# Hand-over from attention to the FFN: filler matmuls on the tensor engine and a new order for the weight-transpose evacuation on the scalar engine

A Trainium2 kernel in raw Bass, reviewed for correctness before it was run.

## The reference

~~~python
import numpy as np
import jax
import jax.numpy as jnp
def _softmax(x, axis=-1):
    return jax.nn.softmax(x, axis=axis)
def _gelu(x):
    return jax.nn.gelu(x, approximate=True)
def _silu(x):
    return jax.nn.silu(x)
def _sigmoid(x):
    return jax.nn.sigmoid(x)
def _layernorm(x, axis=-1, eps=1e-05):
    m = jnp.mean(x, axis=axis, keepdims=True)
    v = jnp.var(x, axis=axis, keepdims=True)
    return (x - m) / jnp.sqrt(v + eps)
def _scatter_add(tgt, idx, src, axis=0):
    return tgt.at[idx].add(src)
def _segment_sum(src, seg, n):
    return jax.ops.segment_sum(src, seg, n)
kernel_name = 'mk_xattn_ffn_d1_seqx_r2_ae0200'
def setup_inputs(seed: int=0):
    np.random.seed(seed)
    _w = jnp.asarray
    def _rec_inputs():
        import jax
        import jax.numpy as jnp
        _rk = jax.random.key(seed)
        x = 7.22e-05 + 1 * jax.random.normal(jax.random.fold_in(_rk, 1), (8, 1024, 1024), jnp.float32)
        _lenS = 1024 - jax.random.randint(jax.random.fold_in(_rk, 7), (8,), 0, max(1, 1024 // 4) + 1, jnp.int32)
        _lenS2 = 64 - jax.random.randint(jax.random.fold_in(_rk, 8), (8,), 0, max(1, 64 // 4) + 1, jnp.int32)
        _ctx_512P = jax.random.normal(jax.random.fold_in(_rk, 11), (8, 16, 256), jnp.float32)
        _ctx_512c = jax.random.dirichlet(jax.random.fold_in(_rk, 511), 0.3 * jnp.ones((16,), jnp.float32), (8, 64))
        _ctx_512t = jnp.einsum('bsk,bkd->bsd', _ctx_512c, _ctx_512P)
        _ctx_512t = _ctx_512t * jax.lax.rsqrt(jnp.mean(jnp.square(_ctx_512t)) + 1e-12) * 0.953939
        ctx_512 = -0.000514642 + 1.00011 * (_ctx_512t + 0.3 * jax.random.normal(jax.random.fold_in(_rk, 611), (8, 64, 256), jnp.float32))
        return (x, ctx_512)
    x, ctx_512 = _rec_inputs()
    def _L0_xattn_setup():
        import jax, jax.numpy as jnp
        import numpy as np
        B, S, H, NH, L = (2, 1024, 1024, 16, 256)
        HD = H // NH
        key = jax.random.key(seed)
        k1, k2, k3, k4, k5 = jax.random.split(key, 5)
        scale = 0.02
        return {'q': jax.random.normal(k1, (B, S, H), dtype=jnp.float32), 'latent_kv': jax.random.normal(k2, (B, S, L), dtype=jnp.float32), 'Wq': jax.random.normal(k3, (H, H), dtype=jnp.float32) * scale, 'Wkv_expand': jax.random.normal(k4, (2 * H, L), dtype=jnp.float32) * scale, 'Wout': jax.random.normal(k5, (H, H), dtype=jnp.float32) * scale}
    _L0_xattn_all = _L0_xattn_setup()
    _L0_xattn_in = {k: v for k, v in _L0_xattn_all.items() if k in ('Wq', 'Wkv_expand', 'Wout')}
    del _L0_xattn_all
    def _L0_ffn_setup():
        import jax, jax.numpy as jnp
        import numpy as np
        E4M3_MAX = 448.0
        def _quant_e4m3(t):
            amax = jnp.max(jnp.abs(t)).astype(jnp.float32)
            scale = jnp.maximum(amax / E4M3_MAX, 1e-12)
            fp8 = (t.astype(jnp.float32) / scale).astype(jnp.float8_e4m3fn)
            return (fp8, scale)
        def _scaled_mm(a_fp8, b_fp8, sa, sb):
            acc = jnp.matmul(a_fp8.astype(jnp.float32), b_fp8.astype(jnp.float32))
            return (acc * (sa * sb)).astype(jnp.bfloat16)
        key = jax.random.key(seed)
        k1, k2 = jax.random.split(key)
        x = jax.random.normal(k1, (4, 1024, 1024), dtype=jnp.bfloat16)
        weight = (jax.random.normal(k2, (1024, 1024), dtype=jnp.bfloat16) * 0.02).astype(jnp.bfloat16)
        return {'x': x, 'weight': weight}
    _L0_ffn_all = _L0_ffn_setup()
    _L0_ffn_in = {k: v for k, v in _L0_ffn_all.items() if k in ('weight',)}
    del _L0_ffn_all
    return {'x': x, 'ctx_512': ctx_512, 'L0_xattn_Wq': _L0_xattn_in['Wq'], 'L0_xattn_Wkv_expand': _L0_xattn_in['Wkv_expand'], 'L0_xattn_Wout': _L0_xattn_in['Wout'], 'L0_ffn_weight': _L0_ffn_in['weight']}
def reference(x, ctx_512, L0_xattn_Wq, L0_xattn_Wkv_expand, L0_xattn_Wout, L0_ffn_weight):
    import jax
    import jax.numpy as jnp
    def _L0_xattn_ref(q, latent_kv, Wq, Wkv_expand, Wout):
        import jax, jax.numpy as jnp
        import numpy as np
        B, S, H, NH, L = (2, 1024, 1024, 16, 256)
        HD = H // NH
        b, sq, _ = q.shape
        sk = latent_kv.shape[1]
        qp = q @ Wq.T
        kv = latent_kv @ Wkv_expand.T
        k, v = jnp.split(kv, 2, axis=-1)
        qh = qp.reshape(b, sq, NH, HD).transpose(0, 2, 1, 3)
        kh = k.reshape(b, sk, NH, HD).transpose(0, 2, 1, 3)
        vh = v.reshape(b, sk, NH, HD).transpose(0, 2, 1, 3)
        inv_sqrt_d = 1.0 / jnp.sqrt(jnp.float32(HD))
        scores = jnp.einsum('bhqd,bhkd->bhqk', qh, kh) * inv_sqrt_d
        causal = jnp.tril(jnp.ones((sq, sk), dtype=bool))
        scores = jnp.where(causal, scores, jnp.finfo(scores.dtype).min)
        attn = jax.nn.softmax(scores, axis=-1)
        out = jnp.einsum('bhqk,bhkd->bhqd', attn, vh)
        out = out.transpose(0, 2, 1, 3).reshape(b, sq, H)
        return out @ Wout.T
    def _L0_ffn_ref(x, weight):
        import jax, jax.numpy as jnp
        import numpy as np
        E4M3_MAX = 448.0
        def _quant_e4m3(t):
            amax = jnp.max(jnp.abs(t)).astype(jnp.float32)
            scale = jnp.maximum(amax / E4M3_MAX, 1e-12)
            fp8 = (t.astype(jnp.float32) / scale).astype(jnp.float8_e4m3fn)
            return (fp8, scale)
        def _scaled_mm(a_fp8, b_fp8, sa, sb):
            acc = jnp.matmul(a_fp8.astype(jnp.float32), b_fp8.astype(jnp.float32))
            return (acc * (sa * sb)).astype(jnp.bfloat16)
        w_fp8, w_scale = _quant_e4m3(weight)
        x2d = x.reshape(-1, x.shape[-1])
        x_fp8, x_scale = _quant_e4m3(x2d)
        out2d = _scaled_mm(x_fp8, w_fp8.T, x_scale, w_scale)
        return out2d.reshape(*x.shape[:-1], out2d.shape[-1])
    x = x + _L0_xattn_ref(_layernorm(x, axis=-1), ctx_512, L0_xattn_Wq, L0_xattn_Wkv_expand, L0_xattn_Wout)
    x = x + _L0_ffn_ref(_layernorm(x, axis=-1), L0_ffn_weight)
    return x
_drawn_inputs = setup_inputs
def setup_inputs(seed=0):
    import zlib
    import numpy as np
    out = dict(_drawn_inputs(seed))
    spreads = {}
    factors = {'L0_xattn_Wq': 4.578}
    for name, (base, spread) in spreads.items():
        noise = np.random.default_rng([zlib.crc32(name.encode()), seed]).standard_normal(out[name].shape)
        drawn = base * np.exp(spread * noise) if base else spread * noise
        out[name] = jnp.asarray(drawn.astype(out[name].dtype))
    for name, factor in factors.items():
        out[name] = (out[name] * factor).astype(out[name].dtype)
    return out
~~~

## The kernel before

This version passed the check below.

Parts that the change does not touch are left out, as marked.

~~~python
from contextlib import ExitStack
import concourse.bass as bass
from concourse import mybir
F32 = mybir.dt.float32
F16 = mybir.dt.float16
BF16 = mybir.dt.bfloat16
U32 = mybir.dt.uint32
ALU = mybir.AluOpType
ACT = mybir.ActivationFunctionType
AX = mybir.AxisListType
ROWS_MAX = bass.bass_isa.ReduceOp.max
P = 128
HD = 64
LN_EPS = 1e-5
E4M3_MAX = 448.0
AMAX_TO = 2.0 ** 13
M_SCALE = 2.0 ** -20
N_SCALE = 2.0 ** -14
XN_SCALE = 2.0 ** 10
P_SCALE = 2.0 ** 14
KV_TO = 2.0 ** 14
AMAX_FLOOR = 2.0 ** -40
ROUND_SHIFT = 2.0 ** 20
ROUND_UNDER = 2.0 ** 20 - 4.0
ROUND_UNDER = 2.0 ** 20 - 4.0
ROUND_LEAST = 1.5 * 2.0 ** 14
EXPONENT_BITS = 0x7F800000
HALF_BIT = 0x00400000
MASKED = -3.0e38
def xattn_ffn_kernel(nc, x, ctx, Wq, Wkv, Wout, Wffn, out):
    B, S, H = x.shape
    SK, L = ctx.shape[1:]
    NH = H // HD
    NP = NH // 2
    CT = H // P
    LT = L // P
    TB = S // P
    T = B * TB
    KEYS = B * SK
    HALF = 512
    REST = SK - 1
    RH = NH // 2 * REST
    assert SK == HD and NP == CT and KEYS == HALF and TB == 8
    x_rows = x.rearrange("b s h -> (b s) h")
    out_rows = out.rearrange("b s h -> (b s) h")
    with ExitStack() as scope:
        def sb(name, shape, dt):
            return scope.enter_context(nc.sbuf_tensor(name, shape, dt))
        def sem(name):
            return scope.enter_context(nc.semaphore(name))
        x1_dram = nc.dram_tensor("x1_scratch", [T * P, H], F32, kind="Internal").ap()
        kv_dram = nc.dram_tensor("kv_scratch", [2, P, 2 * NP, KEYS], F16, kind="Internal").ap()
# ... lines 53 to 57 left out
        v_rows = sb("v_rows", [P, 2, NP, SK], F16)
        w8_raw = sb("w8_raw", [P, CT, H], BF16)
        tile_space = sb("tile_space", [P, 13, H], F32)
        xa = [tile_space[:, i, :] for i in (0, 1)]
# ... lines 62 to 77 left out
        ident = sb("ident", [P, P], F32)
        ident_bf = sb("ident_bf", [P, P], BF16)
        ident_half = sb("ident_half", [P, P], F16)
        causal = sb("causal", [P, SK], F32)
# ... lines 82 to 110 left out
        ps_all = scope.enter_context(nc.psum_tensor("ps_all", [P, 4 * H], F32))
        ps_s, ps_o, ps_x, ps_p = (ps_all[:, i * H:(i + 1) * H] for i in range(4))
        def flat(t):
            return t[:].rearrange("p a b c -> p (a b c)")
# ... lines 115 to 119 left out
        wkv_t = wo_t[:, 1].rearrange("p j c -> p (j c)").bitcast(F32).rearrange("p (a q) -> p a q", a=LT)
        w8_flat = w8_raw[:].rearrange("p j c -> p (j c)").bitcast(F16)
        k_split = [w8_flat[:, i:i + 4096].rearrange("p (j k) -> p j k", k=KEYS) for i in (0, 4096)]
        V_SLOTS = (9, 10, 11, 2)
# ... lines 124 to 127 left out
        PEAK_PS = [ps_p[:, 0:2 * P], ps_s[:, 0:P], ps_o[:, 0:P], ps_o[:, 0:P]]
        unread = [tile_space[:, i, :] for i in (12, 7)]
        NG = 2 * NP
        EVEN, ODD = slice(0, HD), slice(HD, P)
# ... lines 132 to 188 left out
        dev_ready = sem("dev_ready")
        x1_done = sem("x1_done")
        x1_stored = [sem("x1_stored0"), sem("x1_stored1")]
        var1_ready = sem("var1_ready")
        rstd1_ready = sem("rstd1_ready")
        got_w8 = sem("got_w8")
        w_amax_part = sem("w_amax_part")
        w_amax_rows = sem("w_amax_rows")
        w_amax_turned = sem("w_amax_turned")
        w_scale_made = sem("w_scale_made")
        w_quot = sem("w_quot")
        w_value = sem("w_value")
        w_magnitude = sem("w_magnitude")
        x_amax_rows = sem("x_amax_rows")
        x_amax_turned = sem("x_amax_turned")
        o_part = sem("o_part")
        last_p_turned = sem("last_p_turned")
        last_p_ready = sem("last_p_ready")
        end_step = sem("end_step")
        w8_ready = sem("w8_ready")
        w8_full = sem("w8_full")
        w8_read = sem("w8_read")
        quant_ready = sem("quant_ready")
        a_done = sem("a_done")
        got_x1 = [sem(f"got_x1_{i}") for i in range(16)]
        u_ready = sem("u_ready")
        v_ready = sem("v_ready")
        v_first = sem("v_first")
        y_half = sem("y_half")
        y_part = sem("y_part")
        end_sum = sem("end_sum")
        r_ready = sem("r_ready")
        r_full = sem("r_full")
        rt_ready = sem("rt_ready")
        rows_turned = [sem(f"rows_turned{k}") for k in range(4)]
        y_full = sem("y_full")
        y_ready = sem("y_ready")
        sum_ready = sem("sum_ready")
        out_stored = [sem(f"out_stored{i}") for i in range(16)]
        w8_t = wo_t[:, 0].bitcast(BF16)
        w8_ps = [to[:, i:i + HALF].bitcast(BF16) for i in (0, HALF) for to in (ps_p, ps_x)]
        last_p_ps = [to[:, 0:HALF].bitcast(F16) for to in (ps_x, ps_p)]
        LAST_COLS = (slice(0, HALF), slice(HALF, HALF + HALF // 2), slice(HALF + HALF // 2, H))
        LAST_PS = (ps_s, ps_s, ps_o)
        W8_EARLY = 2
        X2 = 16
        x2_m = flat(m_buf).bitcast(F32).rearrange("p (i h) -> p i h", h=H)
        x2 = [x2_m[:, i, :] for i in range(8)] + [tile_space[:, i, :] for i in range(8)]
        flat_n = flat(n_buf)
        v_t, a_t = ([flat_n[:, i * 2048:(i + 1) * 2048].bitcast(F32) for i in (k, k + 1)] for k in (0, 2))
        r_t = [tile_space[:, 10, :].bitcast(BF16)[:, i * H:(i + 1) * H] for i in (0, 1)]
        rt_t = [tile_space[:, 11, :].bitcast(BF16)[:, i * H:(i + 1) * H] for i in (0, 1)]
        y_t = [tile_space[:, 12, :].bitcast(BF16)[:, i * H:(i + 1) * H] for i in (0, 1)]
        rows_buf, turned_buf = (wq_stack[:].rearrange("p h c -> p (h c)")[:, i:i + 4 * H].bitcast(BF16)
                                .rearrange("p (k c) -> p k c", k=4) for i in (0, 4 * H))
        def tile_of(n, parity):
            return n if isinstance(n, int) and n < 2 else n + 1 if parity == 0 else n - 1
        y_ps = [ps_all[:, 0:H], ps_all[:, HALF:HALF + H]]
        r_ps = ps_all[:, 3 * HALF:4 * HALF].bitcast(BF16)
        u_ps = [ps_x, ps_p]
        ORDER0 = "soxsoxposxpos"
        SLOTS0 = [(ps_s, ps_o, ps_x, ps_p)["soxp".index(k)] for k in ORDER0]
        EARLIER0 = [max((m for m in range(n) if ORDER0[m] == ORDER0[n]), default=None) for n in range(13)]
        KV_USES = (3, 4, 5, 6, 9, 10, 11, 12)
        PEAKS_AT = 2
        WOUT_PS = [(ps_o, ps_p, ps_x)[i] for i in (0, 1, 2, 0, 1, 2, 1, 0)]
        WOUT_AT = {1: 3, 2: 4, 3: 5, 4: 6, 5: 7}
        FIRST_PAIR_AT, SECOND_PAIR_AT = 6, 8
        def is_step(tt, n):
            return isinstance(tt, int) and tt == n
        QUAD = CT // 2
        grow_ps = [ps_p, ps_x]
        AMAX_AT = {(1, 2): (0, 1), (1, 3): (2, 3), (1, 4): (4, 5), (1, 5): (6, 7)}
        QUANT_AT = {(3 + a // 2, 2 + a % 2 * 2): a for a in range(CT)}
        def uses(b, grown, c):
            return b * CT + grown * QUAD + c // 2
        PASSES = ((0, 0), (0, 1), (1, 0))
        def place(h):
            return h % 2 * NP + h // 2
        def n_block(c):
            return c % 2 * QUAD + c // 2
        FIRST_PAIRS_AT = {2: 2, 4: 3}
        PAIRS_AT = {0: 1, 5: 2, 8: 3}
        NEXT_PAIR_AT = 2
        KEYS_AT_S = {6: (0, 1)}
        KEYS_AT_O = {2: (2, 3), 5: (4, 5), 8: (6, 7)}
        def rest_of(to):
            return to.rearrange("p (h k) -> p h k", k=SK)[:, :, 1:SK]
        def keys_of(s, c):
            return m_buf[:, s, c, 0:NH * REST].rearrange("p (h k) -> p h k", k=REST)
        def by_bank(t):
# ... lines 280 to 295 left out
        def _(sp):
# ... lines 297 to 300 left out
            def load_wkv(q):
                sp.dma_start(wkv_f[:, 4 * q:4 * q + 4, :], wkv_rows[:, 4 * q:4 * q + 4, :]).then_inc(got_wkv[q], 16)
            def load_x(to, got, t, e):
                sp.dma_start(to[e], x_rows[bass.ds(t * P, P), :]).then_inc(got[e], 16)
            load_wkv(0)
            load_wkv(1)
# ... lines 307 to 354 left out
            def load_w8(half):
                part = slice(4 * half, 4 * half + 4)
                sp.dma_start(w8_raw[:, part, :],
                             Wffn.rearrange("(a p) c -> p a c", p=P)[:, part, :]).then_inc(got_w8, 16)
            def step(b, tt, e, t):
# ... lines 360 to 416 left out
            for k in range(2):
                cols = slice((1 - k) * HALF, (2 - k) * HALF)
                sp.wait_ge(end_sum, k + 1)
                sp.dma_start(out_rows[(T - 1) * P:T * P, cols], x2[X2 - 1][:, cols]).then_inc(out_stored[X2 - 1], 16)
# ... lines 421 to 425 left out
        def _(pool):
# ... lines 427 to 434 left out
            pool.wait_ge(const_made, 5)
            nc.gpsimd.tensor_copy(ident_bf[:], ident[:]).then_inc(const_made, 1)
            nc.gpsimd.tensor_copy(ident_half[:], ident[:]).then_inc(const_made, 1)
            def inverse_deviation(t, e):
# ... lines 439 to 453 left out
            for i in range(X2 - 1):
                add_y(T - X2 + i, i)
        @block.tensor
        def _(pe):
            use = [0]
# ... lines 459 to 468 left out
            pe.wait_ge(got_ctx, 16)
            to = next_slot()
            for lt in range(LT):
                for a in range(KEYS // P):
                    mm = nc.tensor.transpose(to[:, (lt * 4 + a) * P:(lt * 4 + a + 1) * P],
                                             ctx_f[:, a, lt * P:(lt + 1) * P], ident[:])
            mm.then_inc(turned, 1)
            def turn_wkv(q):
                pe.wait_ge(got_wkv[q], 16)
                to = next_slot()
                for lt in range(LT):
                    for a in range(4):
                        mm = nc.tensor.transpose(to[:, (lt * 4 + a) * P:(lt * 4 + a + 1) * P],
                                                 wkv_f[:, 4 * q + a, lt * P:(lt + 1) * P], ident[:])
                mm.then_inc(turned, 1)
            def expand(g2):
                if g2 == 0:
                    pe.wait_ge(ctx_made, 1)
                of = ctx_d if g2 < QUAD else ctx_t
                to = next_slot()
                for half in range(2):
                    g = 2 * g2 + half
                    for lt in range(LT):
                        mm = nc.tensor.matmul(to[:, half * HALF:(half + 1) * HALF],
                                              wkv_t[:, lt, g * P:(g + 1) * P], of[:, lt, :],
                                              start=(lt == 0), stop=(lt == LT - 1))
                mm.then_inc(turned, 1)
            def turn_peaks(i):
                pe.wait_ge(peak_rows, i + 1)
                for k in range(2 if i == 0 else 1):
                    mm = nc.tensor.transpose(PEAK_PS[i][:, k * P:(k + 1) * P], peak_spread[i][:, k * P:(k + 1) * P], ident[:])
                mm.then_inc(peak_turned, 1)
            turn_wkv(0)
# ... lines 502 to 521 left out
            def make_m(ct, n, keys=lambda s, j: k_rows[:, s, j, :]):
                to = grow_ps[ct % 2]
                if not is_step(n, 0):
                    pe.wait_ge(grow_free[ct % 2], n)
                for j in range(NP):
                    for i, (ws, ks) in enumerate(PASSES):
                        for k, rows in enumerate((EVEN, ODD)):
                            h = 2 * j + k
                            mm = nc.tensor.matmul(to[:, place(h) * SK:(place(h) + 1) * SK],
                                                  wq_nat[ws][rows, j, ct * P:(ct + 1) * P], keys(ks, j)[rows],
                                                  start=(i == 0), stop=(i == len(PASSES) - 1))
# ... lines 533 to 535 left out
            WOUT_FREE = ((peak_read, 4), (grow_free[0], 4), (grow_free[1], 4), (wout_lo, 1), (wout_lo, 2),
                         (wout_lo, 3), (wout_lo, 5), (wout_lo, 4))
            def turn_wout(j):
                pe.wait_ge(got_wout[3], 16)
                pe.wait_ge(*WOUT_FREE[j])
                for a in range(CT):
                    mm = nc.tensor.transpose(WOUT_PS[j][:, a * P:(a + 1) * P], wout_f[:, a, j * P:(j + 1) * P], ident[:])
                mm.then_inc(wout_full, 1)
            def make_n_pair(b, m):
# ... lines 545 to 548 left out
                for i, (vs, ws) in enumerate(PASSES):
                    for half in range(2):
                        cols = slice(half * HALF, (half + 1) * HALF)
                        for q, j in enumerate((2 * m, 2 * m + 1)):
                            keys = (EVEN, ODD)[q]
                            for k, rows in enumerate((EVEN, ODD)):
                                mm = nc.tensor.matmul(grow_ps[k][keys, cols], v_rows[rows, vs, j, :],
                                                      wo_t[rows, ws, j, cols],
                                                      start=(i == 0), stop=(i == len(PASSES) - 1))
                                if i == len(PASSES) - 1 and half == 1 and q == 1:
                                    mm.then_inc(grow_full[k], 1)
            def scores(left, weave=lambda c: None, ready=lambda c: None):
                for c in range(CT):
                    ready(c)
                    for i, (ls, rs) in enumerate(PASSES):
                        for half in range(2):
                            mm = nc.tensor.matmul(ps_s[:, half * HALF:half * HALF + RH],
                                                  left[:, ls, c * P:(c + 1) * P],
                                                  m_buf[:, rs, c, half * RH:(half + 1) * RH],
# ... lines 568 to 571 left out
                    weave(c + 1)
            def split_product(to, left, right, full, weave=lambda c: None, ready=lambda c: None, block=lambda c: c):
                for c in range(CT):
                    ready(c)
                    j = block(c)
                    for i, (ls, rs) in enumerate(PASSES):
                        for half in range(2):
                            cols = slice(half * HALF, (half + 1) * HALF)
                            mm = nc.tensor.matmul(to[:, cols], left[:, ls, j * P:(j + 1) * P], right[:, rs, j, cols],
                                                  start=(c == 0 and i == 0),
                                                  stop=(c == CT - 1 and i == len(PASSES) - 1))
                    if c == CT - 1:
                        mm.then_inc(full, 1)
                    weave(c + 1)
            def turn(to, tile, full, by=ident):
                for c in range(CT):
                    mm = nc.tensor.transpose(to[:, c * P:(c + 1) * P], tile[:, c * P:(c + 1) * P], by[:])
                mm.then_inc(full, 1)
            def turn_w8(a):
                pe.wait_ge(w8_ready, a + 1)
                if a >= 4:
                    pe.wait_ge(w8_read, a - 3)
                turn(w8_ps[a % 4], w8_raw[:, a, :], w8_full, ident_bf)
            def turn_last_p(s):
                if s == 0:
                    pe.wait_ge(w8_read, W8_EARLY)
                pe.wait_ge((p_hi, p_lo)[s], T)
                turn(last_p_ps[s], p_rows2[:, s, :], last_p_turned, ident_half)
            def step(b, tt, e, t):
# ... lines 601 to 605 left out
                if not known or t + 1 < T:
# ... lines 607 to 633 left out
                    scores(xt_buf[1 - e], between, m_chunk)
                if last and 1 <= tt <= W8_EARLY:
                    turn_w8(tt - 1)
                if b == 2 and is_step(tt, 5):
                    pe.wait_ge(w_amax_rows, 1)
                    nc.tensor.transpose(ps_x[:, 0:P], w_spread, ident[:]).then_inc(w_amax_turned, 1)
                if known and t == T - 1:
                    pe.wait_ge(last_p_ready, 2)
# ... lines 642 to 649 left out
                elif known and t == T - 1:
                    for k, cols in enumerate(LAST_COLS):
                        if k == 2:
                            pe.wait_ge(x1_ready, t + 1)
                        for c in range(CT):
                            for i, (ls, rs) in enumerate(PASSES):
                                mm = nc.tensor.matmul(LAST_PS[k][:, cols], pt_buf[e][:, ls, c * P:(c + 1) * P],
                                                      n_buf[:, rs, c, cols], start=(c == 0 and i == 0),
                                                      stop=(c == CT - 1 and i == len(PASSES) - 1))
# ... lines 659 to 682 left out
            pe.wait_ge(kv_read, 8)
            def first_chunk(c):
                pe.wait_ge(grow_free[c % 2], c // 2 + 1)
                if c + 2 < CT:
                    first_m(c + 2)
                if c == PEAKS_AT:
                    turn_peaks(3)
            scores(xt_buf[0], ready=first_chunk)
            for j in range(3):
                turn_wout(j)
            for b in range(B):
                batch(pe, b, step, unroll=(b == B - 1))
            for a in range(W8_EARLY, CT):
                turn_w8(a)
            def turn_r(count, m, buf, first=False):
                pe.wait_ge(r_ready, count)
                if not first:
                    pe.wait_ge(rt_ready, m)
                turn(r_ps, r_t[buf], r_full, ident_bf)
            def linear(t, e, left, between=None):
                for k in range(2):
                    half = k ^ e
                    cols = slice(half * HALF, (half + 1) * HALF)
                    if k == 0 and not (isinstance(t, int) and t < 2):
                        pe.wait_ge(y_ready, t - 1)
                    if k == 1 and not is_step(t, 0):
                        pe.wait_ge(y_ready, t)
                    for c in range(CT):
                        mm = nc.tensor.matmul(y_ps[e][:, cols], left[:, c * P:(c + 1) * P], w8_t[:, c, cols],
                                              start=(c == 0), stop=(c == CT - 1))
                    if k == 0 and is_step(t, T - 1):
                        mm.then_inc(y_half, 1)
                    if k == 0 and between is not None:
                        between()
                mm.then_inc(y_full, 1)
            def linear_pair(q, i, last=False):
                t = q * 8 + 2 * i
                k = q * 4 + i
                pe.wait_ge(rt_ready, k + 2)
                linear(t, 0, rt_t[(i + 1) % 2])
                pe.wait_ge(rows_turned[i], q * 16 + 16 if i else q * 16)
                linear(t + 1, 1, turned_buf[:, i],
                       None if last else lambda: turn_r(t + 4, k + 2, i % 2))
            pe.wait_ge(x_amax_rows, 1)
            nc.tensor.transpose(ps_o[:, 0:P], spread, ident[:]).then_inc(x_amax_turned, 1)
            pe.wait_ge(w8_read, CT)
            pe.wait_ge(x1_ready, T + 1)
            turn_r(1, 0, 0, True)
            pe.wait_ge(rt_ready, 1)
            linear(0, 0, rt_t[0], lambda: turn_r(2, 1, 1))
            pe.wait_ge(rt_ready, 2)
            linear(1, 1, rt_t[1], lambda: turn_r(4, 2, 0))
            for i in range(1, 4):
                linear_pair(0, i)
            with pe.Fori(1, T // 8 - 1) as q:
                for i in range(4):
                    linear_pair(q, i)
            for i in range(4):
                linear_pair(T // 8 - 1, i, last=(i == 3))
        @block.scalar
        def _(act):
            def copy_out(n, to):
                act.wait_ge(turned, n + 1)
                nc.scalar.activation(to, SLOTS0[n][:].rearrange("p (a k) -> p a k", a=2),
                                     ACT.Copy).then_inc(turned_read, 1)
            def split_wq_hi(i):
                pairs = slice(2 * i, 2 * i + 2)
                nc.scalar.activation(wq_nat[0][:, pairs, :], wq_f[:, pairs, :], ACT.Copy,
                                     scale=to_f16[:, 0:1]).then_inc(wq_hi, 1)
            def copy_wkv(n, q):
                copy_out(n, wkv_t[:, :, q * HALF:(q + 1) * HALF])
            def split_kv_hi(n, to, col):
                act.wait_ge(turned, n + 1)
                nc.scalar.activation(to, SLOTS0[n][:].rearrange("p (a k) -> p a k", a=2),
                                     ACT.Copy, scale=to_f16[:, col:col + 1]).then_inc(kv_hi, 1)
            def split_k_hi(g2):
                split_kv_hi(3 + g2, k_split[0][:, 2 * g2:2 * g2 + 2, :], 1)
            def split_v_hi(g2):
                split_kv_hi(9 + g2, v_split[g2][:, 0], 3)
            def sum_wout(a):
                act.wait_ge(got_wout[a // 2], 16)
                if a >= 2:
                    act.wait_ge(wout_sum, a - 1)
                nc.scalar.activation(unread[a % 2], wout_f[:, a, :], ACT.Abs, accum_out=peaks[:, a:a + 1]).then_inc(wout_sum, 1)
            def split_wout_hi(j):
                act.wait_ge(wout_full, j + 1)
                nc.scalar.activation(wo_t[:, 0, j, :], WOUT_PS[j][:], ACT.Copy, scale=to_f16[:, 2:3]).then_inc(wout_hi, 1)
            def take_n(c, n):
                act.wait_ge(grow_full[c % 2], n + 1)
                nc.scalar.activation(n_buf[:, 0, n_block(c), :], grow_ps[c % 2][:], ACT.Copy,
                                     scale=N_SCALE).then_inc(grow_hi[c % 2], 1)
            def take_m(c, n):
                act.wait_ge(grow_full[c % 2], n + 1)
                nc.scalar.activation(keys_of(0, c), rest_of(grow_ps[c % 2][:]), ACT.Copy,
# ... lines 777 to 793 left out
            def quotients(a, t):
                act.wait_ge(w_scale_made, 1)
                act.wait_ge(p_lo, t + 1)
                if a > 0:
                    act.wait_ge(w8_ready, a)
                nc.scalar.activation(sub, w8_raw[:, a, :], ACT.Copy, scale=small[:, 5:6]).then_inc(w_quot, 1)
            def w_magnitudes(a, t):
                act.wait_ge(w_value, a + 1)
                act.wait_ge(p_lo, t + 2)
                nc.scalar.activation(sub, ps_p[:], ACT.Abs, scale=ROUND_UNDER).then_inc(w_magnitude, 1)
            def copy_w8(a):
                act.wait_ge(w8_full, a + 1)
                nc.scalar.activation(w8_t[:, :, a * P:(a + 1) * P], w8_ps[a % 4].rearrange("p (c o) -> p c o", c=CT),
                                     ACT.Copy).then_inc(w8_read, 1)
            def step(b, tt, e, t):
                known = isinstance(t, int)
# ... lines 810 to 842 left out
                if grow:
                    grow_m(1)
                if last and 1 <= tt <= W8_EARLY:
                    copy_w8(tt - 1)
                if is_step(tt, TB - 1) and not last:
                    take_n(0, uses(b + 1, 1, 0))
# ... lines 849 to 864 left out
                        grow_m(c)
            copy_out(0, ctx_t)
            copy_wkv(1, 0)
            copy_wkv(2, 1)
            x_high(0, 0)
            act.wait_ge(scales_made, 1)
            split_k_hi(0)
            split_k_hi(1)
            act.wait_ge(got_wkv[2], 16)
            nc.scalar.activation(tile_space[:, 8, :], tile_space[:, 10, :], ACT.Abs, accum_out=peaks[:, 8:9]).then_inc(wkv_sum, 1)
            split_k_hi(2)
            split_k_hi(3)
            sum_wout(0)
            sum_wout(1)
            copy_wkv(7, 2)
            copy_wkv(8, 3)
            act.wait_ge(scales_made, 2)
            for i in range(3):
                split_wq_hi(i)
            sum_wout(2)
            act.wait_ge(scales_made, 3)
            split_v_hi(0)
            split_wq_hi(3)
            split_v_hi(1)
            sum_wout(3)
            split_v_hi(2)
            sum_wout(4)
            split_v_hi(3)
            for c in range(3):
                take_m(c, c // 2)
                sum_wout(5 + c)
            x_high(1, 1)
            for c in range(3, CT):
                take_m(c, c // 2)
            act.wait_ge(scales_made, 4)
            split_wout_hi(0)
            split_wout_hi(1)
            exponentials(0)
            for j in range(2, 6):
                split_wout_hi(j)
            p_high(0)
            split_wout_hi(6)
            split_wout_hi(7)
            for b in range(B):
                batch(act, b, step, unroll=True)
            for a in range(W8_EARLY, CT):
                copy_w8(a)
            def magnitudes(n, j):
                e = j % 2
                t, i = tile_of(n, e), tile_of(j, e) if isinstance(n, int) and n < 2 else j + 1 - 2 * e
                act.wait_ge(got_x1[i], (t - i) * (16 // X2) + 16)
                if not (isinstance(n, int) and n < 2):
                    act.wait_ge(r_ready, n - 1)
                nc.scalar.activation(u_ps[e], x2[i], ACT.Abs, bias=quant_b20[:, bass.ds(t, 1)],
                                     scale=quant_a20[:, bass.ds(t, 1)]).then_inc(u_ready, 1)
            def values(n, j):
                e = j % 2
                t, i = tile_of(n, e), j + 1 - 2 * e
                act.wait_ge(a_done, n - 1)
                nc.scalar.activation(v_t[e], x2[i], ACT.Identity, bias=quant_b[:, bass.ds(t, 1)],
                                     scale=quant_a[:, bass.ds(t, 1)]).then_inc(v_ready, 1)
            def scaled(t, e, first=False):
                act.wait_ge(y_full, t + 1)
                if not first:
                    act.wait_ge(sum_ready, t - 1)
                nc.scalar.activation(y_t[e], y_ps[e], ACT.Copy, scale=small[:, 8:9]).then_inc(y_ready, 1)
            AHEAD = 5
            act.wait_ge(w8_read, CT)
            act.wait_ge(quant_ready, 2)
            for t in range(AHEAD):
                magnitudes(t, t)
                if t >= 2:
                    values(t, t)
            act.wait_ge(quant_ready, 3)
            def step2(t, i, first=False):
                ahead = (i + AHEAD) % X2
                scaled(t, i % 2, first)
                magnitudes(t + AHEAD, ahead)
                values(t + AHEAD, ahead)
            for t in range(2):
                step2(t, t, True)
            with act.Fori(0, T // X2 - 1) as q:
                for i in range(2, 2 + X2):
                    step2(q * X2 + i, i % X2)
            for t in range(T - X2 + 2, T):
                if t + AHEAD < T:
                    step2(t, t % X2)
                elif t < T - 1:
                    scaled(t, t % 2)
            act.wait_ge(sum_ready, T - 2)
            for k in range(2):
                cols = slice((1 - k) * HALF, (2 - k) * HALF)
                act.wait_ge((y_half, y_full)[k], (1, T)[k])
                nc.scalar.activation(y_t[1][:, cols], y_ps[1][:, cols], ACT.Copy,
                                     scale=small[:, 8:9]).then_inc(y_part, 1)
        @block.vector
        def _(dve):
            steps = [0]
            def then(ins):
                steps[0] += 1
                ins.then_inc(dve_step, 1)
                dve.wait_ge(dve_step, steps[0])
            def powers(cols, n, to=AMAX_TO):
                then(nc.vector.tensor_scalar(amax4_all[:, cols], amax4_all[:, cols], AMAX_FLOOR, None, ALU.max))
                then(nc.vector.tensor_scalar(amax4_all[:, cols].bitcast(U32), amax4_all[:, cols].bitcast(U32),
                                             EXPONENT_BITS, None, ALU.bitwise_and))
                then(nc.vector.tensor_scalar(from_f16[:, cols], amax4_all[:, cols], 1.0 / to, None, ALU.mult))
                nc.vector.reciprocal(to_f16[:, cols], from_f16[:, cols]).then_inc(scales_made, 1)
                dve.wait_ge(scales_made, n)
            def wkv_sums(q):
                dve.wait_ge(got_wkv[q], 16)
                then(nc.vector.tensor_reduce(hmax[:, 4 * q:4 * q + 4], wkv_f[:, 4 * q:4 * q + 4, :], AX.X, ALU.add,
                                             apply_absolute_value=True))
            def wq_peak(i):
                dve.wait_ge(got_wq[i], 16)
                then(nc.vector.tensor_reduce(small[:, 4 + i:5 + i], wq_f[:, 2 * i:2 * i + 2, :], AX.XY, ALU.max,
                                             apply_absolute_value=True))
            def split_wq_lo(i):
                pairs = slice(2 * i, 2 * i + 2)
# ... lines 984 to 1020 left out
            def variance(t, e):
                dve.wait_ge(got_xa[e], (t - e) * 8 + 16)
                for half in range(2):
                    nc.vector.bn_stats(stats_a[:, half, :], xa[e][:, half * HALF:(half + 1) * HALF]).then_inc(a_stats, 1)
                dve.wait_ge(a_stats, 2 * t + 2)
                nc.vector.memset(wait_carrier[:], 0.0)
# ... lines 1027 to 1060 left out
            def probabilities(t):
# ... lines 1062 to 1064 left out
                nc.vector.tensor_tensor(heads(pr), heads(ex), across(hinv[:]), ALU.mult).then_inc(p_ready, 1)
            def residual(t, e, stored=True):
                dve.wait_ge(o_full, t + 1)
                dve.wait_ge(got_xr[e], (t - e) * 8 + 16)
# ... lines 1069 to 1072 left out
            def statistics(t, e):
                dve.wait_ge(x1_ready, t + 2)
                for half in range(2):
                    nc.vector.bn_stats(stats_b[:, half, :], x1[e][:, half * HALF:(half + 1) * HALF]).then_inc(b_stats, 1)
                dve.wait_ge(b_stats, 2 * t + 2)
                nc.vector.memset(wait_carrier[:], 0.0)
# ... lines 1079 to 1093 left out
            def w_rounded(a):
                dve.wait_ge(w_magnitude, a + 1)
                then(nc.vector.scalar_tensor_tensor(out=ps_x[:], in0=sub, scalar=ROUND_LEAST, in1=ps_p[:],
                                                    op0=ALU.max, op1=ALU.add))
                nc.vector.scalar_tensor_tensor(out=w8_raw[:, a, :], in0=sub, scalar=ROUND_LEAST, in1=ps_x[:],
                                               op0=ALU.max, op1=ALU.subtract).then_inc(w8_ready, 1)
            def step(b, tt, e, t):
# ... lines 1101 to 1176 left out
                for a in AMAX_AT.get((b, tt), ()):
                    dve.wait_ge(got_w8, 32)
                    nc.vector.tensor_reduce(w_amax[:, a:a + 1], w8_raw[:, a, :], AX.X, ALU.max,
                                            apply_absolute_value=True).then_inc(w_amax_part, 1)
                if (b, tt) == (2, 0):
                    dve.wait_ge(w_amax_part, CT)
# ... lines 1183 to 1196 left out
            def spread_peaks(i, rows):
                nc.vector.tensor_copy(peak_spread[i].rearrange("p (k q) -> p k q", q=P),
                                      rows.unsqueeze(2).to_broadcast([P, 2 if i == 0 else 1, P])).then_inc(peak_rows, 1)
            def all_peaks(i, to):
                dve.wait_ge(peak_turned, i + 1)
                nc.vector.tensor_reduce(to, PEAK_PS[i].rearrange("p (k q) -> p k q", q=P), AX.X,
                                        ALU.max).then_inc(peak_read, 1)
                dve.wait_ge(peak_read, i + 1)
            dve.wait_ge(got_ctx, 16)
            then(nc.vector.tensor_reduce(small[:, 8:9], ctx_f, AX.XY, ALU.max, apply_absolute_value=True))
            wkv_sums(0)
            wkv_sums(1)
# ... lines 1209 to 1233 left out
            dve.wait_ge(got_wkv[3], 16)
            then(nc.vector.tensor_reduce(peaks[:, 9:10], wkv_f[:, 12:16, :], AX.XY, ALU.add, apply_absolute_value=True))
            dve.wait_ge(wkv_sum, 1)
            then(nc.vector.tensor_reduce(small[:, 12:13], peaks[:, 8:10], AX.X, ALU.max))
# ... lines 1238 to 1281 left out
            for b in range(B):
                batch(dve, b, step, unroll=True)
            edge = small[:, 8:14]
            dve.wait_ge(got_xr[1], (T - 2) * 8 + 16)
# ... lines 1286 to 1330 left out
            def shifted(t, e, first=False):
# ... lines 1332 to 1337 left out
                nc.vector.scalar_tensor_tensor(out=a_t[e], in0=u_ps[e], scalar=ROUND_LEAST, in1=v_t[e], op0=ALU.max,
                                               op1=ALU.add).then_inc(a_done, 1)
            def rounded(n, e, to):
                dve.wait_ge(a_done, n + 1)
                nc.vector.scalar_tensor_tensor(out=to, in0=u_ps[e], scalar=ROUND_LEAST, in1=a_t[e], op0=ALU.max,
# ... lines 1343 to 1385 left out
_INS = ['x', 'ctx_512', 'L0_xattn_Wq', 'L0_xattn_Wkv_expand', 'L0_xattn_Wout', 'L0_ffn_weight']
_OUTS = [((8, 1024, 1024), 'float32')]
def kernel(**inputs):
# ... lines 1389 to 1394 left out
    for name in _INS:
        a = _np.ascontiguousarray(inputs[name])
        arrays[f"in_{name}_dram"] = a
        args.append(nc.dram_tensor(f"in_{name}_dram", a.shape, _mybir.dt.from_np(a.dtype), kind="ExternalInput").ap())
    for i, (shape, dtype) in enumerate(_OUTS):
        dt = _mybir.dt.from_np(_np.dtype(dtype))
        args.append(nc.dram_tensor(f"out_{i}_dram", shape, dt, kind="ExternalOutput").ap())
# ... lines 1402 to 1405 left out
~~~

## The change

Between the end of attention and the first FFN matmul, the tensor engine waits for the quantisation scale and the first rounded rows. The change fills that gap with throwaway bf16 matmuls, `GAP_MATMULS` before the first row transpose and `TURN_MATMULS` after it, so that the PE clock stays warm when `linear(0, ...)` starts. It also shortens the critical path on the scalar engine: the first `magnitudes` is issued before the last transposed weight chunk is copied out. The PE wait for all eight weight chunks moves down to just before the first `linear`.

~~~diff
--- before.py
+++ after.py
@@ -230,8 +230,9 @@
         last_p_ps = [to[:, 0:HALF].bitcast(F16) for to in (ps_x, ps_p)]
         LAST_COLS = (slice(0, HALF), slice(HALF, HALF + HALF // 2), slice(HALF + HALF // 2, H))
         LAST_PS = (ps_s, ps_s, ps_o)
         W8_EARLY = 2
+        GAP_MATMULS, TURN_MATMULS = 21, 3
         X2 = 16
         x2_m = flat(m_buf).bitcast(F32).rearrange("p (i h) -> p i h", h=H)
         x2 = [x2_m[:, i, :] for i in range(8)] + [tile_space[:, i, :] for i in range(8)]
         flat_n = flat(n_buf)
@@ -724,11 +725,16 @@
                 linear(t + 1, 1, turned_buf[:, i],
                        None if last else lambda: turn_r(t + 4, k + 2, i % 2))
             pe.wait_ge(x_amax_rows, 1)
             nc.tensor.transpose(ps_o[:, 0:P], spread, ident[:]).then_inc(x_amax_turned, 1)
-            pe.wait_ge(w8_read, CT)
+            def run_on(n, to):
+                for k in range(n):
+                    nc.tensor.matmul(to, ident_bf[:], w8_raw[:, k % CT, 0:HALF], start=True, stop=True)
+            run_on(GAP_MATMULS, ps_all[:, 3 * HALF:4 * HALF])
             pe.wait_ge(x1_ready, T + 1)
             turn_r(1, 0, 0, True)
+            run_on(TURN_MATMULS, ps_all[:, 0:HALF])
+            pe.wait_ge(w8_read, CT)
             pe.wait_ge(rt_ready, 1)
             linear(0, 0, rt_t[0], lambda: turn_r(2, 1, 1))
             pe.wait_ge(rt_ready, 2)
             linear(1, 1, rt_t[1], lambda: turn_r(4, 2, 0))
@@ -906,9 +912,9 @@
             split_wout_hi(6)
             split_wout_hi(7)
             for b in range(B):
                 batch(act, b, step, unroll=True)
-            for a in range(W8_EARLY, CT):
+            for a in range(W8_EARLY, CT - 1):
                 copy_w8(a)
             def magnitudes(n, j):
                 e = j % 2
                 t, i = tile_of(n, e), tile_of(j, e) if isinstance(n, int) and n < 2 else j + 1 - 2 * e
@@ -928,11 +934,14 @@
                 if not first:
                     act.wait_ge(sum_ready, t - 1)
                 nc.scalar.activation(y_t[e], y_ps[e], ACT.Copy, scale=small[:, 8:9]).then_inc(y_ready, 1)
             AHEAD = 5
-            act.wait_ge(w8_read, CT)
+            act.wait_ge(w8_read, CT - 1)
             act.wait_ge(quant_ready, 2)
             for t in range(AHEAD):
+                if t == 1:
+                    copy_w8(CT - 1)
+                    act.wait_ge(w8_read, CT)
                 magnitudes(t, t)
                 if t >= 2:
                     values(t, t)
             act.wait_ge(quant_ready, 3)
~~~

## The check

The check is the build for the chip, then a run in the instruction-level simulator with its race detector on. The run must end, and the outputs must be finite and agree with the reference within bounds. The ways it can end:

A. it passes
B. a data race: two accesses to the same memory (SBUF, PSUM or DRAM) that nothing orders, a PSUM bank conflict among them
C. a semaphore race: a wait that different increments can meet, or an increment or clear that is not ordered with a wait and can change what the wait sees
D. deadlock or hang: instructions wait on each other for ever, whether the build finds the cycle, the simulator stops, or the run times out
E. NaN or inf turns up in an output or on the way
F. wrong values: finite, but they differ from the reference by more than the check allows
G. a read of memory that was never written or still holds another tile's data, or an access out of bounds
H. the build refuses the kernel: no space, an operand or instruction that the hardware rules do not allow, or a check of the builder such as low-precision accumulation
I. the chip stops the program with an error

## The review, before the run

**Evacuation of weight chunk 7 against `u_ps[0]` (least trusted).**
- `ps_all` is cut into `ps_s` (banks 0-1), `ps_o` (2-3), `ps_x` (4-5) and `ps_p` (6-7).
- `w8_ps` is built with `for i in (0, HALF) for to in (ps_p, ps_x)`. Its entries are therefore bank 6, bank 4, bank 7 and bank 5.
- `copy_w8(7)` reads `w8_ps[7 % 4]`, which is entry 3: `ps_x[:, HALF:]`, bank 5.
- `u_ps = [ps_x, ps_p]`, and `magnitudes(0, 0)` has `e = 0`. It writes all 1024 columns of `ps_x`, banks 4 and 5.

In the old order, `act.wait_ge(w8_read, CT)` put all eight copies before that write. The new order waits only for `CT - 1`, runs `magnitudes(0, 0)`, and reaches `copy_w8(CT - 1)` at `t == 1`. The placement would suit a chunk in `ps_p`, which `magnitudes(1, 1)` overwrites, but chunk 7 is in `ps_x`.

**What orders these accesses.**
- PE's write of chunk 7 precedes `magnitudes(0)`. `turn_w8(7)` comes before the `x_amax_turned` transpose in PE order, and ACT waits on `quant_ready`, which should follow from that transpose.
- `magnitudes(0)` then writes bank 5 and increments `u_ready`. The next ACT instruction, `copy_w8(7)`, reads bank 5 after waiting only on `w8_full`, which the earlier PE transpose has already raised to 8. Nothing waits for the ACT write to complete.
- Elsewhere the kernel guards same-engine hazards explicitly: `then` on DVE, `wout_sum` in `sum_wout`, and the old wait on `w8_read`. A detector that demands these guards will report this pair.
- Once `u_ready` reaches 1, DVE may read `u_ps[0]` while ACT reads bank 5 for the copy. No semaphore orders the two. The Trainium skill's PSUM page counts two engines reading one bank and quadrant together as a collision.

**Values if nothing stopped the run.** Chunk 7 would be fp32 magnitudes viewed as bf16. Half the elements would be low mantissa halves, and about 1 in 256 of those has an all-ones exponent. Over 128 x 512 words that is some 256 NaN or inf values in `w8_t`. The data is lost in any interleaving that respects program order.

**Filler into bank 3.** `run_on(GAP_MATMULS, ...)` now precedes `pe.wait_ge(x1_ready, T + 1)`. The last attention tile leaves its final quarter in `ps_o[:, 768:1024]`, also bank 3. PE has already waited on `x_amax_rows`. The maximum needs the last tile's residual, so that read should be complete. The deriving DVE lines are not shown, so this is likely safe but not fully closed. The filler does not touch the amax transpose in bank 2.

**Filler into bank 0.** It comes after `x1_ready` reaches `T + 1`, so the last reads of `ps_s` are done. `linear(0, 0, ...)` later restarts that bank with `start=(c == 0)`. Safe.

**Filler operands.** `ident_bf` is 128 x 128 bf16, and `w8_raw[:, k % CT, 0:HALF]` is 512 bf16 columns. The fp32 output is one bank. `turn_w8(7)` has already waited for `w8_ready` 8, so every chunk is written and finite. No visible later write touches `w8_raw`. Safe.

**`r_ps` after the filler.** Both are PE writes in program order, and `turn_r` overwrites the whole bank. Safe.

**Semaphore counts and deadlock.** ACT still makes eight `w8_read` increments: 2 early, 5 in the loop and 1 at `t == 1`. `turn_w8(7)` needs `w8_read >= 4`. `turn_r(1, ...)` needs `r_ready` 1, which follows from `u_ready` 1, issued before `copy_w8(7)`. There is no cycle.

**`w8_t` before use.** `pe.wait_ge(w8_read, CT)` still precedes the first `linear`. The ordering holds, but the contents of chunk 7 do not.

Chances: A 3%, B 68%, C 1%, D 1%, E 16%, F 9%, G 1%, H 0.5%, I 0.5%.

Forecast: B.

## The result

The version produced NaN or inf.

~~~text
NonfiniteError: ps_all has 257 nan elements, 0.196075439453125%
~~~

## The repair

A later version passed the same check. Against the failing version:

~~~diff
--- before.py
+++ after.py
@@ -220,19 +220,19 @@
         r_ready = sem("r_ready")
         r_full = sem("r_full")
         rt_ready = sem("rt_ready")
         rows_turned = [sem(f"rows_turned{k}") for k in range(4)]
         y_full = sem("y_full")
         y_ready = sem("y_ready")
         sum_ready = sem("sum_ready")
         out_stored = [sem(f"out_stored{i}") for i in range(16)]
         w8_t = wo_t[:, 0].bitcast(BF16)
-        w8_ps = [to[:, i:i + HALF].bitcast(BF16) for i in (0, HALF) for to in (ps_p, ps_x)]
+        w8_ps = [to[:, i:i + HALF].bitcast(BF16) for to, i in ((ps_p, 0), (ps_x, 0), (ps_x, HALF), (ps_p, HALF))]
         last_p_ps = [to[:, 0:HALF].bitcast(F16) for to in (ps_x, ps_p)]
         LAST_COLS = (slice(0, HALF), slice(HALF, HALF + HALF // 2), slice(HALF + HALF // 2, H))
         LAST_PS = (ps_s, ps_s, ps_o)
         W8_EARLY = 2
         GAP_MATMULS, TURN_MATMULS = 21, 3
         X2 = 16
         x2_m = flat(m_buf).bitcast(F32).rearrange("p (i h) -> p i h", h=H)
         x2 = [x2_m[:, i, :] for i in range(8)] + [tile_space[:, i, :] for i in range(8)]
         flat_n = flat(n_buf)
~~~

## Why

**The fault.** Chunk 7 of the transposed FFN weight sits in a PSUM bank that the scalar engine overwrites before it copies the chunk out.

The slots come from `w8_ps = [... for i in (0, HALF) for to in (ps_p, ps_x)]`. In order they are bank 6, bank 4, bank 7 and bank 5. `copy_w8(a)` reads `w8_ps[a % 4]`, so chunk 7 is read from entry 3, the upper half of `ps_x`.

The order on the scalar engine is:
1. The loop `range(W8_EARLY, CT - 1)` copies chunks up to 6, and `act.wait_ge(w8_read, CT - 1)` passes at 7.
2. At `t` = 0, `magnitudes(0, 0)` has `e` = 0. It writes all of `u_ps[0]`, which is `ps_x`, banks 4 and 5. This destroys chunk 7.
3. At `t` = 1, `copy_w8(CT - 1)` reads bank 5. Its wait on `w8_full` has long been met by PE's transpose.

Before the change, the wait for `w8_read` to reach `CT` stood ahead of the first `magnitudes`.

**The arithmetic of the message.** 257 elements at 0.196075439453125% make a checked view of 131072 elements. That is 128 × 1024, the size of `w8_ps[3]` seen as bf16.

The bank then holds 65536 fp32 magnitudes, and each is read as two bf16 values. The upper halves carry finite exponents. The lower halves are low mantissa bits. If these are close to uniform, 65536 / 256 = 256 of them have an all-ones exponent. About 2 of those are inf, which leaves about 254 NaN. The tool counted 257.

A `y_ps` view also has 131072 fp32 elements. However, one NaN weight makes its output column NaN in all 128 rows, so some 254 of them spread over the 64 columns that low halves reach would give thousands of NaN elements, not 257. The message therefore fits the read by `copy_w8(7)`, not a later `linear` result.

**The repair.** One line changes, the order of `w8_ps`. It becomes bank 6, bank 4, bank 5, bank 7.
- Chunk 6 now lies in bank 5. It is copied before `act.wait_ge(w8_read, CT - 1)` passes, so `ps_x` is free for `magnitudes(0, 0)`.
- Chunk 7 now lies in bank 7, inside `ps_p`. The first `magnitudes` to overwrite it is `magnitudes(1, 1)`, which follows `copy_w8(CT - 1)` and `act.wait_ge(w8_read, CT)`.

This cures the fault, because the data is alive when it is read. It also ends the sharing of bank 5 between the copy and any DVE read of `u_ps[0]`.

`run_on`, its counts, and the moved PE wait on `w8_read` are the same in the passing version, so they do not cause the failure by themselves.

**Not settled.** The message names no instruction. It also does not show whether the race detector would have objected to the unguarded write and read of bank 5 had the run gone on.

## On a chip

Yes, it would do harm, though nothing here was run on a chip. The Trainium skill's TensorE page calls the ScalarE queue strict FIFO, so `magnitudes(0, 0)` would start ahead of the copy and write over chunk 7, at least in large part, before the copy reads it, and output columns 896 to 1023 would be computed with garbage weights. If DVE read `u_ps[0]` during the copy, the skill's PSUM page would also make that a bank collision, but the code shown does not settle whether they overlap.

## The review in hindsight

The review named the cause exactly: chunk 7 in bank 5, overwritten by `magnitudes(0, 0)` before `copy_w8(7)`. It even predicted "some 256 NaN or inf values", but chose B and gave E 16%.

The step that went wrong is the weight put on "A detector that demands these guards will report this pair." The forecast took it as likely that two consecutive scalar-engine accesses count as a race, on the evidence that the kernel guards such pairs elsewhere. A guard in the code does not show what the detector requires. That is no argument against the guards themselves.

Its second ground for B was a DVE read of `u_ps[0]` beside the copy. That needs DVE to be released by a semaphore and, if the checker asks for it, to overlap the copy. The destroyed data, by its own words, is lost "in any interleaving that respects program order". `copy_w8(CT - 1)` is the next scalar-engine activation after `magnitudes(0, 0)`, and its input already holds NaN bit patterns. Asking which event is certain and comes first favoured E, although the code alone does not fix which complaint the checker raises first.

## What to carry to other kernels

When a copy-out is moved past another write on the same engine, list the bank of every slot that is still live and compare it with what the write covers. Do this with the real index, such as `a % 4`, through the comprehension that builds the slots. Program order does not protect data if the order itself puts the overwrite first. fp32 words whose low mantissa bits are close to uniform, read through a bf16 view, give NaN patterns in roughly 1 of 256 low halves, so a lost bf16 buffer can show up as a non-finite value instead of a race or a wrong result.
